# A change to a kernel

A Trainium2 kernel in raw Bass. Each change is traced through the code before it is run; then its result is given, and at the end why.

## The inputs

From the reference program:

~~~python
kernel_name = 'mk_conv_seq_d2_conv_nchw256_8379a1'
_drawn_inputs = setup_inputs
def setup_inputs(seed: int = 0):
    np.random.seed(seed)
    _w = jnp.asarray
    def _rec_inputs():
        import jax
        import jax.numpy as jnp
        _gk = jax.random.key(seed)
        x = -0.0002928 + 1 * jax.random.normal(jax.random.fold_in(_gk, 1), (4, 256, 64, 64), jnp.float32)
        return x
    x = _rec_inputs()
    def _L0_conv_setup():
        import jax, jax.numpy as jnp
        import numpy as np
        from jax import lax
        B, C, H, W = (4, 256, 64, 64)
        DN = ('NCHW', 'OIHW', 'NCHW')
        key = jax.random.key(seed)
        k1, k2, k3, k4, k5 = jax.random.split(key, 5)
        x = jax.random.normal(k1, (B, C, H, W), dtype=jnp.float32)
        w1 = jax.random.normal(k2, (128, C, 7, 7), dtype=jnp.float32) * 0.02
        b1 = jax.random.normal(k3, (128,), dtype=jnp.float32) * 0.02
        w2 = jax.random.normal(k4, (49, 128, 1, 1), dtype=jnp.float32) * 0.02
        b2 = jax.random.normal(k5, (49,), dtype=jnp.float32) * 0.02
        return {'x': x, 'w1': w1, 'b1': b1, 'w2': w2, 'b2': b2}
    _L0_conv_all = _L0_conv_setup()
    _L0_conv_in = {k: v for k, v in _L0_conv_all.items() if k in ('w1', 'b1', 'w2', 'b2', )}
    del _L0_conv_all
    def _L1_conv_setup():
        import jax, jax.numpy as jnp
        import numpy as np
        LN_EPS = 1e-05
        key = jax.random.key(seed)
        k0, k1, k2, k3, k4 = jax.random.split(key, 5)
        B_, F_, H_, T_ = (8, 256, 64, 512)
        S = 32
        x = jax.random.normal(k0, (B_, F_, H_, T_), dtype=jnp.float32)
        A = 0.1 * jax.random.normal(k1, (S, S), dtype=jnp.float32)
        Bvec = 0.1 * jax.random.normal(k2, (S,), dtype=jnp.float32)
        Cmat = 0.1 * jax.random.normal(k3, (S, F_), dtype=jnp.float32)
        D = 0.1 * jax.random.normal(k4, (F_,), dtype=jnp.float32)
        ln_w = jnp.ones((F_,), dtype=jnp.float32)
        ln_b = jnp.zeros((F_,), dtype=jnp.float32)
        return {'x': x, 'A': A, 'Bvec': Bvec, 'Cmat': Cmat, 'D': D, 'ln_w': ln_w, 'ln_b': ln_b}
    _L1_conv_all = _L1_conv_setup()
    _L1_conv_in = {k: v for k, v in _L1_conv_all.items() if k in ('A', 'Bvec', 'Cmat', 'D', 'ln_w', 'ln_b', )}
    del _L1_conv_all
    return {
        "x": x,
        "L0_conv_w1": _L0_conv_in["w1"],
        "L0_conv_b1": _L0_conv_in["b1"],
        "L0_conv_w2": _L0_conv_in["w2"],
        "L0_conv_b2": _L0_conv_in["b2"],
        "L1_conv_A": _L1_conv_in["A"],
        "L1_conv_Bvec": _L1_conv_in["Bvec"],
        "L1_conv_Cmat": _L1_conv_in["Cmat"],
        "L1_conv_D": _L1_conv_in["D"],
        "L1_conv_ln_w": _L1_conv_in["ln_w"],
        "L1_conv_ln_b": _L1_conv_in["ln_b"],
    }
def setup_inputs(seed=0):
    import zlib
    import numpy as np
    out = dict(_drawn_inputs(seed))
    spreads = {'L1_conv_ln_w': (1.0, 0.2), 'L1_conv_ln_b': (0.0, 0.1)}
    factors = {'L0_conv_b1': 8.0, 'L0_conv_b2': 3.067}
    for name, (base, spread) in spreads.items():
        noise = np.random.default_rng([zlib.crc32(name.encode()), seed]).standard_normal(out[name].shape)
        drawn = base * np.exp(spread * noise) if base else spread * noise
        out[name] = jnp.asarray(drawn.astype(out[name].dtype))
    for name, factor in factors.items():
        out[name] = (out[name] * factor).astype(out[name].dtype)
    return out
~~~

## The kernel

This version passes the check below. Parts that the changes do not touch are left out, as marked.

~~~python
from contextlib import ExitStack
import concourse.bass as bass
from concourse import mybir
F32 = mybir.dt.float32
F16 = mybir.dt.float16
U32 = mybir.dt.uint32
ALU = mybir.AluOpType
ACT = mybir.ActivationFunctionType
AX = mybir.AxisListType.X
ABSMAX = bass.bass_isa.ReduceOp.absmax
P = 128
BATCH, CH, HEIGHT, WIDTH = 4, 256, 64, 64
HALVES = CH // P
MID = 128
K7 = 7
TAPS = K7 * K7
ROWS, COLS = HEIGHT // 2, WIDTH // 2
PAD = 3
PROWS, PCOLS = ROWS + 2 * PAD, COLS + 2 * PAD
TILE_ROWS = ROWS // 2
VROWS = TILE_ROWS + 2
UNITS = BATCH * 2
STREAMS = 4 * 2 * K7 + K7
DIRECT = 4 * 2 * K7
TILES = 2 * (ROWS // 4)
BROWS = 4 + 2 * PAD
BANK = 512
LO = 64
STATE = 32
LN_EPS = 1e-5
SEL_TAPS = ((0, 7), (3, 7), (2, 7), (1, 7), (0, 6), (0, 5), (0, 4))
SEL_AT = PAD * COLS + COLS - 1 - PAD
ATT_SCALE = 4096.0
# ... lines 34 to 39 stand in the diff
    with ExitStack() as ctx:
        def sb(name, shape, dt=F32):
            return ctx.enter_context(nc.sbuf_tensor(name, shape, dt))
        def sem(name):
            return ctx.enter_context(nc.semaphore(name))
        xv = x.rearrange("b (h p) (r e) w -> b e h p r w", p=P, e=2)
        ov = out.rearrange("b (h p) (r e) w -> b e h p r w", p=P, e=2)
        id32 = sb("id32", [P, P])
        id16 = sb("id16", [P, P], F16)
        sel = sb("sel", [P, len(SEL_TAPS), (BROWS + 4) * COLS], F16)
        ones = sb("ones", [P, P])
        eps = sb("eps", [P, 1])
        W = sb("W", [P, 2, HALVES, STREAMS, TAPS], F16)
        bias = sb("bias", [P, 1])
        winv = sb("winv", [P, 1])
        yc = sb("yc", [P, HALVES, WIDTH])
        dcol = sb("dcol", [P, HALVES])
        lnw = sb("lnw", [P, HALVES])
        lnb = sb("lnb", [P, HALVES])
        raw = sb("raw", [P, 2, HALVES, PROWS, WIDTH])
        X = sb("X", [P, 2, HALVES, 2, ROWS, PCOLS], F16)
        V = sb("V", [P, 2, 2, HALVES, 2, VROWS, PCOLS], F16)
        raw_in = [sem("raw_in_even"), sem("raw_in_odd")]
        T = sb("T", [P, 2, VROWS, WIDTH])
# ... lines 64 to 66 left out
        with ExitStack() as early:
            def tmp(name, shape, dt=F32):
                return early.enter_context(nc.sbuf_tensor(name, shape, dt))
            def ptmp(name, shape):
                return early.enter_context(nc.psum_tensor(name, shape, F32))
            w1raw = tmp("w1raw", [P, HALVES, P * TAPS])
            wc = tmp("wc", [P, HALVES, K7, K7 * TAPS])
            ut = tmp("ut", [P, HALVES, 2, 2, K7 * TAPS])
            w2raw = tmp("w2raw", [TAPS, MID])
            w2t = tmp("w2t", [MID, MID])
            b1col = tmp("b1col", [MID, 1])
            b2col = tmp("b2col", [P, 1])
            wmax = tmp("wmax", [P, HALVES * K7 + 1])
            wall = tmp("wall", [P, 1])
            wsc = tmp("wsc", [P, 6])
            powA = tmp("powA", [STATE, 2, 2, STATE])
            states = tmp("states", [STATE, WIDTH])
            cm = tmp("cm", [STATE, CH])
            pst = ptmp("pst", [P, 2, BANK])
            pcomp = ptmp("pcomp", [P, 3, 2 * BANK])
        HL = sb("HL", [P, 16, P], F16)
        AT = sb("AT", [P, 2, ROWS + 12, COLS], F16)
        Z = sb("Z", [P, TILE_ROWS, 2, COLS])
        E = sb("E", [P, 16, TAPS])
        st = sb("st", [P, 4, 16])
        XT = sb("XT", [P, 2, TILES, HALVES, P], F16)
        band = sb("band", [P, 2, TILES, BROWS, COLS], F16)
        tg = sb("tg", [P, HALVES, 16, WIDTH])
        o = sb("o", [P, 2, HALVES, 16, WIDTH])
        chs = sb("chs", [P, 2 * BANK])
        rs = sb("rs", [P, 2 * BANK])
        ms = ctx.enter_context(nc.psum_tensor("ms", [P, 2, BANK], F32))
        cv = ctx.enter_context(nc.psum_tensor("cv", [P, 2, BANK], F32))
# ... lines 100 to 106 stand in the diff
        s_comp, s_wcp, s_wmax, s_wall = sem("composite_ready"), sem("composite_copied"), sem("wmax_steps"), sem("wmax_all")
        s_wscale, s_u = sem("wscale_steps"), sem("row_transform_steps")
        w_high, w_low = sem("w_high"), sem("w_low")
        s_bsum, s_bias = sem("bias_summed"), sem("bias_steps")
        s_at, s_pow, s_powc = sem("a_turned"), sem("powers_ready"), sem("powers_copied")
        s_yc, s_ycc = sem("yc_ready"), sem("yc_copied")
        late_cleared = sem("late_cleared")
        cv_zeroed = sem("cv_zeroed")
        amax_part, amax_all, scale_steps = sem("amax_part"), sem("amax_all"), sem("scale_steps")
        xhi, xlo = sem("x_high"), sem("x_low")
        tsum, vhi, vlo = sem("transform_sum"), sem("v_high"), sem("v_low")
        conv_done, z_evac = sem("conv_phase_done"), sem("logits_added")
        lt_ready, soft, exp_done = sem("logits_turned"), sem("softmax_steps"), sem("exp_done")
        hl_hi, ht_ready, at_copy = sem("att_high"), sem("att_turned"), sem("att_copied")
        sel_done, bhi, blo = sem("band_spread"), sem("band_high"), sem("band_low")
        y_done, t_made, gelu_done, o_made = sem("y_done"), sem("t_made"), sem("gelu_done"), sem("o_made")
        os_made, mean_done, d_made = sem("os_made"), sem("mean_done"), sem("centred")
        sq_made, ss_made, var_done = sem("squared"), sem("ss_made"), sem("var_done")
        ln_done, rstd, normed, affine = sem("ln_done"), sem("rstd"), sem("normed"), sem("affine_done")
        out_dma = sem("out_dma")
        xt_done, xt_high, xt_low = sem("x_turned"), sem("x_turned_high"), sem("x_turned_low")
        def weight_parts():
            for part, u in ((0, 0), (4, 3), (3, 2), (1, None), (2, None)):
                for h in range(HALVES):
                    if part == 4:
                        yield (h, DIRECT, K7, wc[:, h, u, :], 3)
                    elif u is None:
                        yield (h, 14 * part, 14, ut[:, h, part - 1], 4)
                    else:
                        yield (h, 14 * part, 14, wc[:, h, u:u + 5:4, :], 3)
# ... lines 137 to 142 left out
        column = lambda a: a.rearrange("(p o) -> p o", o=1)
        block = ctx.enter_context(nc.Block())
        @block.sync
        def _(sp):
# ... lines 147 to 160 left out
            sp.dma_start(w2raw[:, :], w2.rearrange("k m a b -> k (m a b)")).then_inc(s_w2, 16)
            for h in range(HALVES):
                sp.dma_start(w1raw[:, h, :],
                             w1.rearrange("m (h c) a b -> h m (c a b)", h=HALVES)[h]).then_inc(s_w1[h], 16)
# ... lines 165 to 173 left out
        def _(pool):
# ... lines 175 to 177 left out
            def unit(n, par, tail=True, prep=True):
                if tail:
                    m = n - 1
                    for q in range(2):
# ... lines 182 to 184 left out
                        nc.gpsimd.tensor_tensor(chs[:, :], o[:, q, 0].rearrange("p r w -> p (r w)"),
                                                o[:, q, 1].rearrange("p r w -> p (r w)"), ALU.add).then_inc(os_made, 1)
                        pool.wait_ge(sq_made, 4 * m + 2 * q + 2)
                        pool.wait_ge(mean_done, 2 * m + q + 1)
                        nc.gpsimd.tensor_tensor(chs[:, :], tg[:, 0].rearrange("p r w -> p (r w)"),
                                                tg[:, 1].rearrange("p r w -> p (r w)"), ALU.add).then_inc(ss_made, 1)
                if prep:
# ... lines 192 to 194 left out
            def constants():
                for n, t in enumerate((id32, id16)):
# ... lines 197 to 202 left out
                for slot in range(2):
                    for r in (0, PAD + ROWS):
                        nc.gpsimd.memset(raw[:, slot, :, r:r + PAD, :], 0.0).then_inc(s_border, 1)
                for c in (0, PAD + COLS):
                    nc.gpsimd.memset(X[:].rearrange("p l h w r c -> p (l h w r) c")[:, :, c:c + PAD],
                                     0.0).then_inc(s_border, 1)
                    nc.gpsimd.memset(V[:].rearrange("p s l h w r c -> p (s l h w r) c")[:, :, c:c + PAD],
                                     0.0).then_inc(s_border, 1)
                nc.gpsimd.memset(sel[:, :, :], 0.0).then_inc(s_sel, 1)
                for n, base in enumerate((0, -LO)):
                    pool.wait_ge(s_sel, 7 * n + 1)
                    for s, (v0, v1) in enumerate(SEL_TAPS):
                        v = sel[:, s, SEL_AT:SEL_AT + K7 * COLS].rearrange("p (u c) -> p u c", u=K7)[:, :, v0:v1]
                        nc.gpsimd.affine_select(out=v, in_=v, compare_op=ALU.not_equal, fill=1.0, base=base - v0,
                                                pattern=[[-K7, K7], [-1, v1 - v0]],
                                                channel_multiplier=1).then_inc(s_sel, 1)
            constants()
            pool.wait_ge(s_wmax, HALVES * K7 + 1)
            nc.gpsimd.partition_all_reduce(wall[:, :], wmax[:, HALVES * K7:], P, ABSMAX).then_inc(s_wall, 1)
# ... lines 222 to 225 left out
            unit(7, 1, prep=False)
            unit(8, 0, prep=False)
        @block.tensor
        def _(pe):
            def conv(n, first, last, warm=True):
                n_zero = not warm
                for step in range(first, last):
# ... lines 233 to 242 left out
                    if j < 28:
                        h, s = j // 14, j % 14
                        g, v, slot = s // K7, s % K7, p % 2
                        stream = 14 * TRANSFORM[p] + s
                        mov = lambda l, w: V[:, slot, l, h, w, 2 * g:2 * g + TILE_ROWS, v:v + COLS]
                    else:
                        if j == 28:
                            pe.wait_ge(xlo, 2 * n + 2)
                        h, v = (j - 28) // K7, (j - 28) % K7
                        stream = DIRECT + v
                        mov = lambda l, w: X[:, l, h, w, p:ROWS:2, v:v + COLS]
                    for k, (wl, xl) in enumerate(((0, 0), (0, 1), (1, 0))):
                        for w in range(2):
                            ins = pe.matmul(cv[LO * w:LO * w + TAPS, p % 2, :], W[:, wl, h, stream, :], mov(xl, w),
                                            start=(j == 0 and k == 0),
                                            stop=(j == PHASE_STEPS[p] - 1 and k == 2))
                    if j == PHASE_STEPS[p] - 1:
                        ins.then_inc(conv_done, 1)
            def turn_logits(m):
                pe.wait_ge(z_evac, 6 * m + 6)
                for t in range(8):
                    ins = pe.transpose(ms[:, t // 4, (t % 4) * P:(t % 4 + 1) * P],
                                       Z[:, 2 * t:2 * t + 2].rearrange("p a e c -> p (a e c)"), id32[:, :])
# ... lines 266 to 319 left out
            def turn_x(n, par, g, warm=True):
# ... lines 321 to 324 left out
                for t in range(2):
                    for h in range(HALVES):
# ... lines 327 to 329 left out
                        ins = pe.transpose(wk[:, g % 4, c:c + P], rows[:, w:4 * WIDTH:2], id32[:, :])
                ins.then_inc(xt_done, 1)
            def unit(n, par):
# ... lines 333 to 339 left out
                    conv(n, (17, 20)[r > 0] + 2 * max(r - 1, 0), 20 + 2 * r)
                    spread(m, r)
                for y in range(8):
                    conv(n, (38, 42)[y > 0] + 2 * max(y - 1, 0), 42 + 2 * y)
                    apply(m, y)
                conv(n, 56, MEAN_0)
                mean(m, 0)
                conv(n, MEAN_0, VARIANCE_0)
                variance(m, 0)
                conv(n, VARIANCE_0, MEAN_1)
                mean(m, 1)
                conv(n, MEAN_1, VARIANCE_1)
                variance(m, 1)
                conv(n, VARIANCE_1, 84)
                for g in range(8):
                    conv(n, (84, 88)[g > 0] + 2 * max(g - 1, 0), 88 + 2 * g)
# ... lines 356 to 398 stand in the diff
            conv(0, 42, 84, warm=False)
            for g in range(8):
                turn_x(0, 0, g, warm=False)
            conv(0, 84, 140, warm=False)
            pe.wait_ge(s_sel, 15)
            pe.wait_ge(s_const, 2)
            with nc.tensor.Fori(0, UNITS // 2 - 1) as i:
                unit(2 * i + 1, 1)
                unit(2 * i + 2, 0)
            unit(UNITS - 1, 1)
            m = UNITS - 1
            turn_logits(m)
            turn_attention(m, 0)
            turn_attention(m, 1)
            for r in range(BROWS):
                spread(m, r)
# ... lines 415 to 420 left out
        def _(act):
            def v_high(n, par, p, cold=False):
                if not (cold and p < 2):
                    act.wait_ge(conv_done, 4 * n + p - 1)
                for h in range(HALVES):
                    act.wait_ge(tsum, 8 * n + 2 * p + h + 1)
                    nc.scalar.activation(V[:, p % 2, 0, h, :, :, PAD:PAD + COLS],
                                         T[:, h].rearrange("p r (c w) -> p w r c", w=2), ACT.Identity,
                                         scale=sc[:, par, 3:4]).then_inc(vhi, 1)
            def x_high(n, par):
                for h in range(HALVES):
                    nc.scalar.activation(X[:, 0, h, :, :, PAD:PAD + COLS],
                                         raw[:, par, h, PAD:PAD + ROWS, :].rearrange("p r (c w) -> p w r c", w=2),
                                         ACT.Identity, scale=sc[:, par, 3:4]).then_inc(xhi, 1)
# ... lines 435 to 439 left out
            def softmax(m):
# ... lines 441 to 443 left out
                nc.scalar.copy(HL[:, :, 0:TAPS], E[:, :, :]).then_inc(hl_hi, 1)
# ... lines 445 to 459 left out
            def squares(m, q):
                act.wait_ge(o_made, 8 * m + 8)
                if q:
                    act.wait_ge(ss_made, 2 * m + 1)
                for h in range(HALVES):
                    act.wait_ge(d_made, 4 * m + 2 * q + h + 1)
                    nc.scalar.activation(tg[:, h], o[:, q, h], ACT.Square).then_inc(sq_made, 1)
            def finish(m, q):
                if q == 0:
                    act.preload_act_table_set("natural_log_exp_and_others")
                act.wait_ge(var_done, 2 * m + q + 1)
                nc.scalar.activation(rs[:, :], ms[:].rearrange("p a b -> p (a b)"), ACT.Ln,
                                     bias=eps[:, :]).then_inc(ln_done, 1)
                act.wait_ge(ln_done, 2 * m + q + 1)
                nc.scalar.activation(rs[:, :], rs[:, :], ACT.Exp, scale=-0.5).then_inc(rstd, 1)
                for h in range(HALVES):
# ... lines 476 to 487 stand in the diff
                turned_attention(m)
                if conv:
                    v_high(n, par, 1)
                band_high(m)
                gelus(m)
                squares(m, 0)
                if conv:
                    v_high(n, par, 2)
                finish(m, 0)
                squares(m, 1)
                finish(m, 1)
                if conv:
                    turned_x(n, par)
                    v_high(n, par, 3)
                if nxt:
                    prep(n + 1, 1 - par)
            def weights_high(first, last):
                for h, s0, k, src, scale in list(weight_parts())[first:last]:
                    nc.scalar.activation(weight_set(0, h, s0, k), src, ACT.Identity,
                                         scale=wsc[:, scale:scale + 1]).then_inc(w_high, 1)
# ... lines 508 to 528 stand in the diff
            v_high(0, 0, 3)
            prep(1, 1)
            act.wait_ge(late_cleared, 2)
            act.preload_act_table_set("natural_log_exp_and_others")
            with nc.scalar.Fori(0, UNITS // 2 - 1) as i:
                unit(2 * i + 1, 1)
                unit(2 * i + 2, 0)
            unit(7, 1, nxt=False)
# ... lines 537 to 549 stand in the diff
                    nc.vector.scalar_tensor_tensor(
                        out=V[:, p % 2, 1, h, :, :, PAD:PAD + COLS], in0=T[:, h].rearrange("p r (c w) -> p w r c", w=2),
                        scalar=sc[:, par, 3:4], in1=V[:, p % 2, 0, h, :, :, PAD:PAD + COLS],
                        op0=ALU.mult, op1=ALU.subtract).then_inc(vlo, 1)
            def x_low(n, par):
                for h in range(HALVES):
                    dve.wait_ge(xhi, 2 * n + h + 1)
                    nc.vector.scalar_tensor_tensor(
                        out=X[:, 1, h, :, :, PAD:PAD + COLS],
                        in0=raw[:, par, h, PAD:PAD + ROWS, :].rearrange("p r (c w) -> p w r c", w=2),
                        scalar=sc[:, par, 3:4], in1=X[:, 0, h, :, :, PAD:PAD + COLS],
                        op0=ALU.mult, op1=ALU.subtract).then_inc(xlo, 1)
            def scales(n, par, part=0):
                if part != 2:
                    dve.wait_ge(raw_in[par], 16 * (n - par) + 32)
                    for h in range(HALVES):
                        nc.vector.tensor_reduce(amx[:, par, h:h + 1],
                                                raw[:, par, h, PAD:PAD + ROWS, :].rearrange("p r w -> p (r w)"), AX,
                                                ALU.max, apply_absolute_value=True).then_inc(amax_part, 1)
                if part == 1:
                    return
                dve.wait_ge(amax_all, n + 1)
                s = lambda c, k=1: sc[:, par, c:c + k]
                nc.vector.tensor_scalar(s(0), aall[:, par, 0:1], aall[:, par, 1:2], 1e-30, ALU.max,
                                        ALU.max).then_inc(scale_steps, 1)
                dve.wait_ge(scale_steps, 8 * n + 1)
                nc.vector.tensor_scalar(s(1).bitcast(U32), s(0).bitcast(U32), 0x7F800000, None,
                                        ALU.bitwise_and).then_inc(scale_steps, 1)
                dve.wait_ge(scale_steps, 8 * n + 2)
                nc.vector.reciprocal(s(2), s(1)).then_inc(scale_steps, 1)
                nc.vector.tensor_scalar(s(4), s(1), winv[:, :], 2.0 ** -13, ALU.mult, ALU.mult).then_inc(scale_steps, 1)
                nc.vector.tensor_scalar(s(6), s(1), 2.0 ** -13 / ATT_SCALE, None, ALU.mult).then_inc(scale_steps, 1)
                dve.wait_ge(scale_steps, 8 * n + 5)
                nc.vector.tensor_scalar(s(3), s(2), 2.0 ** 13, None, ALU.mult).then_inc(scale_steps, 1)
                nc.vector.tensor_scalar(s(5), s(4), -1.0, None, ALU.mult).then_inc(scale_steps, 1)
                nc.vector.tensor_scalar(s(7, 2), dcol[:, :], s(6), None, ALU.mult).then_inc(scale_steps, 1)
                dve.wait_ge(scale_steps, 8 * n + 8)
# ... lines 587 to 592 left out
            def add_logits(n, par, p, turned=True):
                dve.wait_ge(conv_done, 4 * n + p + 1)
                src = cv[:, p % 2, :].rearrange("p (r c) -> p r c", c=COLS)
                if p < 2:
                    if p == 0 and turned:
                        dve.wait_ge(lt_ready, n)
                    nc.vector.tensor_scalar(Z[:, :, p, :], src, sc[:, par, 4:5], bias[:, :], ALU.mult,
                                            ALU.add).then_inc(z_evac, 1)
                else:
                    dve.wait_ge(z_evac, 6 * n + (2, 4)[p - 2])
                    for e in range(2):
                        k = 5 if p == 3 and e == 1 else 4
                        nc.vector.scalar_tensor_tensor(out=Z[:, :, e, :], in0=src, scalar=sc[:, par, k:k + 1],
                                                       in1=Z[:, :, e, :], op0=ALU.mult, op1=ALU.add).then_inc(z_evac, 1)
            def softmax(m):
                dve.wait_ge(lt_ready, m + 1)
                logits = ms[:].rearrange("p b (i k) -> p (b i) k", k=LO)[:, :, 0:TAPS]
                wide = lambda c: st[:, c, :].unsqueeze(2).broadcast_to([P, 16, TAPS])
                nc.vector.tensor_reduce(st[:, 0, :], logits, AX, ALU.max).then_inc(soft, 1)
# ... lines 612 to 614 left out
                nc.vector.tensor_reduce(st[:, 1, :], E[:, :, :], AX, ALU.add).then_inc(soft, 1)
# ... lines 616 to 622 left out
                nc.vector.tensor_tensor(HL[:, :, LO:LO + TAPS], E[:, :, :], HL[:, :, 0:TAPS],
# ... lines 624 to 629 left out
            def outputs(m, par, q):
                for h in range(HALVES):
                    for w in range(2):
                        y = 4 * q + 2 * h + w
                        dve.wait_ge(y_done, 8 * m + y + 1)
                        nc.vector.scalar_tensor_tensor(
                            out=tg[:, h, :, w:WIDTH:2], in0=wk[:, y % 4, :].rearrange("p (r c) -> p r c", c=COLS),
                            scalar=sc[:, par, 7 + h:8 + h],
                            in1=yc[:, h, w:WIDTH:2].unsqueeze(1).broadcast_to([P, 16, COLS]),
                            op0=ALU.mult, op1=ALU.add).then_inc(t_made, 1)
                for h in range(HALVES):
                    dve.wait_ge(gelu_done, 4 * m + 2 * q + h + 1)
                    for w in range(2):
                        y = 4 * q + 2 * h + w
                        nc.vector.scalar_tensor_tensor(
                            out=o[:, q, h, :, w:WIDTH:2], in0=wk[:, y % 4, :].rearrange("p (r c) -> p r c", c=COLS),
                            scalar=sc[:, par, 6:7], in1=tg[:, h, :, w:WIDTH:2],
                            op0=ALU.mult, op1=ALU.add).then_inc(o_made, 1)
                dve.wait_ge(o_made, 8 * m + 4 * q + 4)
            flat = lambda a: a.rearrange("p r w -> p (r w)")
            def centre(m, q):
                dve.wait_ge(mean_done, 2 * m + q + 1)
                dve.wait_ge(os_made, 2 * m + q + 1)
                for h in range(HALVES):
                    nc.vector.tensor_tensor(flat(o[:, q, h]), flat(o[:, q, h]), ms[:].rearrange("p a b -> p (a b)"),
                                            ALU.subtract).then_inc(d_made, 1)
            def normalise(m, q):
                dve.wait_ge(rstd, 2 * m + q + 1)
                dve.wait_ge(sq_made, 4 * m + 2 * q + 2)
# ... lines 659 to 667 stand in the diff
                softmax(m)
                if conv:
                    v_low(n, par, 1)
                band_low(m)
                if conv:
                    add_logits(n, par, 0)
                outputs(m, 1 - par, 0)
                outputs(m, 1 - par, 1)
                centre(m, 0)
                if conv:
                    v_low(n, par, 2)
                normalise(m, 0)
                centre(m, 1)
                normalise(m, 1)
                if conv:
                    add_logits(n, par, 1)
                    turned_x_low(n, par)
                    v_low(n, par, 3)
                if nxt:
                    scales(n + 1, 1 - par)
                if conv:
                    add_logits(n, par, 2)
                if nxt:
# ... lines 691 to 719 stand in the diff
                nc.vector.tensor_tensor(ut[:, h, 1], ut[:, h, 1], wc[:, h, 1:6:4, :], ALU.subtract).then_inc(s_u, 1)
            def weight_scales():
                dve.wait_ge(s_wall, 1)
                nc.vector.tensor_scalar(wsc[:, 0:1], wall[:, :], 1e-30, None, ALU.max).then_inc(s_wscale, 1)
                dve.wait_ge(s_wscale, 1)
                nc.vector.tensor_scalar(wsc[:, 1:2].bitcast(U32), wsc[:, 0:1].bitcast(U32), 0x7F800000, None,
                                        ALU.bitwise_and).then_inc(s_wscale, 1)
                dve.wait_ge(s_wscale, 2)
                nc.vector.reciprocal(wsc[:, 2:3], wsc[:, 1:2]).then_inc(s_wscale, 1)
                nc.vector.tensor_scalar(winv[:, :], wsc[:, 1:2], 2.0 ** -13, None, ALU.mult).then_inc(s_wscale, 1)
                dve.wait_ge(s_wscale, 4)
                nc.vector.tensor_scalar(wsc[:, 3:4], wsc[:, 2:3], 2.0 ** 13, None, ALU.mult).then_inc(s_wscale, 1)
                nc.vector.tensor_scalar(wsc[:, 4:5], wsc[:, 2:3], 2.0 ** 12, None, ALU.mult).then_inc(s_wscale, 1)
                dve.wait_ge(s_wscale, 6)
            def weights_low(first, last):
                for n, (h, s0, k, src, scale) in list(enumerate(weight_parts()))[first:last]:
                    dve.wait_ge(w_high, n + 1)
                    nc.vector.scalar_tensor_tensor(out=weight_set(1, h, s0, k), in0=src, scalar=wsc[:, scale:scale + 1],
                                                   in1=weight_set(0, h, s0, k), op0=ALU.mult,
                                                   op1=ALU.subtract).then_inc(w_low, 1)
            nc.vector.memset(b2col[:, :], 0.0).then_inc(s_b2z, 1)
            nc.vector.memset(w2t[:, :], 0.0).then_inc(s_w2z, 1)
# ... lines 742 to 772 stand in the diff
            add_logits(0, 0, 1)
            turned_x_low(0, 0)
            v_low(0, 0, 3)
            scales(1, 1)
            add_logits(0, 0, 2)
            prep(1, 1)
            with nc.vector.Fori(0, UNITS // 2 - 1) as i:
                unit(2 * i + 1, 1)
                unit(2 * i + 2, 0)
            unit(7, 1, nxt=False)
            unit(8, 0, conv=False, nxt=False)
_INS = ["x", "L0_conv_w1", "L0_conv_b1", "L0_conv_w2", "L0_conv_b2", "L1_conv_A", "L1_conv_Bvec", "L1_conv_Cmat",
        "L1_conv_D", "L1_conv_ln_w", "L1_conv_ln_b"]
_OUT = (BATCH, CH, HEIGHT, WIDTH)
def kernel(**inputs):
    import numpy as _np
# ... lines 789 to 800 left out
~~~

## The check

Each version is built for the chip and then run in the instruction-level simulator with its race detector on. The run must end, and the outputs must be finite and agree with the reference within bounds. A version can fail by a data race, a semaphore race, a deadlock, NaN or inf, wrong values, a read of memory that it has not written, or a refusal by the build. The simulator fills memory that was never written with NaN and refuses most reads of bytes that still belong to an earlier tile. The race detector takes semaphore waits and drains, with what follows from them, as order. Queue order serves between TensorE's matmuls and transposes, except in the row-tile case below; on another engine it does not order a compute instruction's write after an earlier compute instruction's read, whatever the distance. It also counts as data races, when nothing orders them, two engines on one PSUM bank and 32-partition quadrant, reads included; two matmuls from different row tiles of one tiling mode into one bank and quadrant; and two Pool instructions in which different Q7 cores both read or both write the same 16 partitions, the cores being counted from each operand's start partition. A wait on an engine's compute instruction covers its earlier compute instructions. Most reads of SBUF or PSUM bytes last written under another tensor's name are refused, padding included.

## Change 1, to the kernel above

~~~diff
--- before.py
+++ after.py
@@ -34,6 +34,7 @@
 TRANSFORM = (0, 3, 1, 2)
 PHASE_STEPS = (42, 42, 28, 28)
 PHASE_START = (0, 42, 84, 112)
+SCAN_STEPS = 6
 MEAN_0, VARIANCE_0, MEAN_1, VARIANCE_1 = 58, 69, 72, 83
 ROW_PAIRS = {0: (0, 2, ALU.subtract), 1: (1, 2, ALU.add), 2: (2, 1, ALU.subtract), 3: (3, 1, ALU.subtract)}
 def conv_seq_kernel(nc, x, w1, b1, w2, b2, A, Bvec, Cmat, D, ln_w, ln_b, out):
@@ -100,7 +101,7 @@
         wk = ctx.enter_context(nc.psum_tensor("wk", [P, 4, BANK], F32))
         ms16 = ms[:].bitcast(F16)
         s_w1 = [sem("w1_in_0"), sem("w1_in_1")]
-        s_w2, s_scan_in, s_small = sem("w2_in"), sem("scan_in"), sem("small_in")
+        s_w2, s_scan_in, s_bias_in, s_small = sem("w2_in"), sem("scan_in"), sem("biases_in"), sem("small_in")
         s_ident, s_sel, s_const, s_border = sem("ident_set"), sem("select_set"), sem("constants_set"), sem("borders_set")
         s_b2z, s_w2z = sem("b2_cleared"), sem("w2t_cleared")
         s_w2t, s_w2s = sem("w2_turned"), sem("w2t_copied")
@@ -356,43 +357,44 @@
                     turn_x(n, par, g)
                 conv(n, 102, 140)
                 pe.wait_ge(ln_done, 2 * n)
-            def scan_states():
-                pe.wait_ge(s_scan_in, 48)
-                pe.transpose(pst[0:STATE, 0, 0:STATE], powA[:, 0, 0, :], id32[0:STATE, 0:STATE]).then_inc(s_at, 1)
-                for j in range(6):
-                    n = 1 << j
-                    pe.wait_ge(s_powc, 3 * j + 1)
-                    pe.matmul(pst[0:STATE, 0, 0:n], powA[:, j % 2, 1, :], states[:, 0:n], start=True, stop=True)
-                    pe.matmul(pst[0:STATE, 0, 64:96], powA[:, j % 2, 1, :], powA[:, j % 2, 0, :],
-                              start=True, stop=True)
-                    pe.matmul(pst[0:STATE, 0, 128:160], powA[:, j % 2, 0, :], powA[:, j % 2, 1, :],
-                              start=True, stop=True).then_inc(s_pow, 1)
-                pe.wait_ge(s_powc, 19)
-                for h in range(HALVES):
-                    last = pe.matmul(pst[:, 0, h * WIDTH:(h + 1) * WIDTH], cm[:, h * P:(h + 1) * P], states[:, :],
+            def scan_step(j):
+                n = 1 << j
+                pe.wait_ge(s_powc, 3 * j + 1)
+                pe.matmul(pst[0:STATE, 0, 0:n], powA[:, j % 2, 1, :], states[:, 0:n], start=True, stop=True)
+                pe.matmul(pst[0:STATE, 0, 64:96], powA[:, j % 2, 1, :], powA[:, j % 2, 0, :], start=True, stop=True)
+                pe.matmul(pst[0:STATE, 0, 128:160], powA[:, j % 2, 0, :], powA[:, j % 2, 1, :],
+                          start=True, stop=True).then_inc(s_pow, 1)
+            def composite(g):
+                h, u = g // K7, g % K7
+                if u == 0:
+                    pe.wait_ge(s_w1[h], 16)
+                if g >= 3:
+                    pe.wait_ge(s_wcp, g - 2)
+                w1h = w1raw[:, h, :].rearrange("m (c t) -> m t c", t=TAPS)
+                for v in range(K7):
+                    last = pe.matmul(pcomp[:, g % 3, v * P:(v + 1) * P], w1h[:, u * K7 + v, :], w2t[:, :],
                                      start=True, stop=True)
-                last.then_inc(s_yc, 1)
-            def composite():
-                for g in range(HALVES * K7):
-                    h, u = g // K7, g % K7
-                    if u == 0:
-                        pe.wait_ge(s_w1[h], 16)
-                    if g >= 3:
-                        pe.wait_ge(s_wcp, g - 2)
-                    w1h = w1raw[:, h, :].rearrange("m (c t) -> m t c", t=TAPS)
-                    for v in range(K7):
-                        last = pe.matmul(pcomp[:, g % 3, v * P:(v + 1) * P], w1h[:, u * K7 + v, :], w2t[:, :],
-                                         start=True, stop=True)
-                    last.then_inc(s_comp, 1)
+                last.then_inc(s_comp, 1)
             pe.wait_ge(s_ident, 2)
             pe.wait_ge(s_w2, 16)
             pe.transpose(pst[:, 1, 0:TAPS], w2raw[:, :], id32[0:TAPS, 0:TAPS]).then_inc(s_w2t, 1)
-            scan_states()
             pe.wait_ge(s_w2s, 1)
-            pe.wait_ge(s_small, 16 * 9)
+            for g in range(K7):
+                composite(g)
+            pe.wait_ge(s_scan_in, 48)
+            pe.transpose(pst[0:STATE, 0, 0:STATE], powA[:, 0, 0, :], id32[0:STATE, 0:STATE]).then_inc(s_at, 1)
+            for g in range(K7, 2 * K7):
+                composite(g)
+                if g - K7 < SCAN_STEPS:
+                    scan_step(g - K7)
+            pe.wait_ge(s_powc, 3 * SCAN_STEPS + 1)
+            for h in range(HALVES):
+                last = pe.matmul(pst[:, 0, h * WIDTH:(h + 1) * WIDTH], cm[:, h * P:(h + 1) * P], states[:, :],
+                                 start=True, stop=True)
+            last.then_inc(s_yc, 1)
+            pe.wait_ge(s_bias_in, 48)
             pe.matmul(pst[0:TAPS, 1, 0:1], w2t[:, 0:TAPS], b1col[:, :], start=True, stop=True)
             pe.matmul(pst[LO:LO + TAPS, 1, 0:1], w2t[:, 0:TAPS], b1col[:, :], start=True, stop=True).then_inc(s_bsum, 1)
-            composite()
             pe.wait_ge(s_border, 8)
             pe.wait_ge(cv_zeroed, 1)
             conv(0, 0, 42, warm=False)
@@ -476,12 +478,11 @@
                     act.wait_ge(normed, 4 * m + 2 * q + h + 1)
                     nc.scalar.activation(o[:, q, h], o[:, q, h], ACT.Identity, bias=lnb[:, h:h + 1],
                                          scale=lnw[:, h:h + 1]).then_inc(affine, 1)
-            def prep(n, par, cold=False):
+            def prep(n, par):
                 act.wait_ge(scale_steps, 8 * n + 8)
-                if not cold:
-                    act.wait_ge(conv_done, 4 * n - 2)
+                act.wait_ge(conv_done, 4 * n - 2)
                 x_high(n, par)
-                v_high(n, par, 0, cold)
+                v_high(n, par, 0)
             def unit(n, par, conv=True, nxt=True):
                 m = n - 1
                 softmax(m)
@@ -508,21 +509,24 @@
             act.dma_start(powA[:, 0, 0, :], A).then_inc(s_scan_in, 16)
             act.dma_start(states[:, 0:1], column(Bvec)).then_inc(s_scan_in, 16)
             act.dma_start(cm[:, :], Cmat).then_inc(s_scan_in, 16)
-            act.dma_start(b1col[:, :], column(b1)).then_inc(s_small, 16)
+            act.dma_start(b1col[:, :], column(b1)).then_inc(s_bias_in, 16)
             act.wait_ge(s_b2z, 1)
             for p0 in (0, LO):
-                act.dma_start(b2col[p0:p0 + TAPS, :], column(b2)).then_inc(s_small, 16)
+                act.dma_start(b2col[p0:p0 + TAPS, :], column(b2)).then_inc(s_bias_in, 16)
             for dst, src in ((dcol, D), (lnw, ln_w), (lnb, ln_b)):
                 for h in range(HALVES):
                     act.dma_start(dst[:, h:h + 1], column(src[h * P:(h + 1) * P])).then_inc(s_small, 16)
-            act.wait_ge(s_small, 16 * 9)
+            act.wait_ge(s_wscale, 6)
+            weights_high(0, 2)
+            act.wait_ge(scale_steps, 8)
+            v_high(0, 0, 0, cold=True)
+            x_high(0, 0)
+            weights_high(2, 4)
             act.wait_ge(s_const, 2)
-            act.wait_ge(s_wscale, 6)
-            weights_high(0, 4)
-            prep(0, 0, cold=True)
+            act.wait_ge(s_small, 16 * 6)
             act.wait_ge(s_u, 6)
+            v_high(0, 0, 1, cold=True)
             weights_high(4, 10)
-            v_high(0, 0, 1, cold=True)
             v_high(0, 0, 2)
             act.wait_ge(w_low, 10)
             turned_x(0, 0)
@@ -537,13 +541,17 @@
             unit(8, 0, conv=False, nxt=False)
         @block.vector
         def _(dve):
-            def v_low(n, par, p, cold=False):
+            def v_low(n, par, p):
+                transform(n, par, p)
+                v_parts(n, par, p)
+            def transform(n, par, p, cold=False):
                 r0, r1, op = ROW_PAIRS[TRANSFORM[p]]
                 for h in range(HALVES):
                     if not (cold and p == 0):
                         dve.wait_ge(vlo, 8 * n + 2 * p + h - 1)
                     nc.vector.tensor_tensor(T[:, h], raw[:, par, h, r0:r0 + 2 * VROWS - 1:2, :],
                                             raw[:, par, h, r1:r1 + 2 * VROWS - 1:2, :], op).then_inc(tsum, 1)
+            def v_parts(n, par, p):
                 for h in range(HALVES):
                     dve.wait_ge(vhi, 8 * n + 2 * p + h + 1)
                     dve.wait_ge(tsum, 8 * n + 2 * p + h + 1)
@@ -659,9 +667,9 @@
                 for h in range(HALVES):
                     dve.wait_ge(d_made, 4 * m + 2 * q + h + 1)
                     nc.vector.tensor_tensor(flat(o[:, q, h]), flat(o[:, q, h]), rs[:, :], ALU.mult).then_inc(normed, 1)
-            def prep(n, par, cold=False):
+            def prep(n, par):
                 x_low(n, par)
-                v_low(n, par, 0, cold)
+                v_low(n, par, 0)
             def unit(n, par, conv=True, nxt=True):
                 m = n - 1
                 add_logits(m, 1 - par, 3)
@@ -691,29 +699,24 @@
                     prep(n + 1, 1 - par)
                 dve.wait_ge(out_dma, 64 * n)
                 dve.wait_ge(ss_made, 2 * n)
-            def scan_copies():
-                dve.wait_ge(s_at, 1)
-                nc.vector.tensor_copy(powA[:, 0, 1, :], pst[0:STATE, 0, 0:STATE]).then_inc(s_powc, 1)
-                for j in range(6):
-                    n = 1 << j
-                    dve.wait_ge(s_pow, j + 1)
-                    nc.vector.tensor_scalar(states[:, n:2 * n], pst[0:STATE, 0, 0:n], states[:, n - 1:n], None,
-                                            ALU.add).then_inc(s_powc, 1)
-                    nc.vector.tensor_copy(powA[:, (j + 1) % 2, 0, :], pst[0:STATE, 0, 64:96]).then_inc(s_powc, 1)
-                    nc.vector.tensor_copy(powA[:, (j + 1) % 2, 1, :], pst[0:STATE, 0, 128:160]).then_inc(s_powc, 1)
-                    dve.wait_ge(s_powc, 3 * j + 4)
-                dve.wait_ge(s_yc, 1)
-                nc.vector.tensor_copy(yc[:, :, :], pst[:, 0, 0:HALVES * WIDTH].rearrange(
-                    "p (h w) -> p h w", h=HALVES)).then_inc(s_ycc, 1)
-            def composite_copies(h):
-                for g in range(h * K7, h * K7 + K7):
-                    dve.wait_ge(s_comp, g + 1)
-                    nc.vector.tensor_copy(wc[:, h, g % K7, :].rearrange("p (v k) -> p v k", v=K7),
-                                          pcomp[:, g % 3, 0:K7 * P].rearrange("p (v k) -> p v k", v=K7)[:, :, 0:TAPS]
-                                          ).then_inc(s_wcp, 1)
-                    dve.wait_ge(s_wcp, g + 1)
-                    nc.vector.tensor_reduce(wmax[:, g:g + 1], wc[:, h, g % K7, :], AX, ALU.max,
-                                            apply_absolute_value=True).then_inc(s_wmax, 1)
+            def scan_copies(j):
+                n = 1 << j
+                dve.wait_ge(s_pow, j + 1)
+                nc.vector.tensor_scalar(states[:, n:2 * n], pst[0:STATE, 0, 0:n], states[:, n - 1:n], None,
+                                        ALU.add).then_inc(s_powc, 1)
+                nc.vector.tensor_copy(powA[:, (j + 1) % 2, 0, :], pst[0:STATE, 0, 64:96]).then_inc(s_powc, 1)
+                nc.vector.tensor_copy(powA[:, (j + 1) % 2, 1, :], pst[0:STATE, 0, 128:160]).then_inc(s_powc, 1)
+                dve.wait_ge(s_powc, 3 * j + 4)
+            def composite_copy(g):
+                h, u = g // K7, g % K7
+                dve.wait_ge(s_comp, g + 1)
+                nc.vector.tensor_copy(wc[:, h, u, :].rearrange("p (v k) -> p v k", v=K7),
+                                      pcomp[:, g % 3, 0:K7 * P].rearrange("p (v k) -> p v k", v=K7)[:, :, 0:TAPS]
+                                      ).then_inc(s_wcp, 1)
+                dve.wait_ge(s_wcp, g + 1)
+                nc.vector.tensor_reduce(wmax[:, g:g + 1], wc[:, h, u, :], AX, ALU.max,
+                                        apply_absolute_value=True).then_inc(s_wmax, 1)
+            def row_transform(h):
                 nc.vector.tensor_tensor(ut[:, h, 1], wc[:, h, 0:5:4, :], wc[:, h, 2:7:4, :], ALU.add).then_inc(s_u, 1)
                 dve.wait_ge(s_u, 3 * h + 1)
                 nc.vector.tensor_tensor(ut[:, h, 0], ut[:, h, 1], wc[:, h, 1:6:4, :], ALU.add).then_inc(s_u, 1)
@@ -742,31 +745,46 @@
             dve.wait_ge(s_w2z, 1)
             dve.wait_ge(s_w2t, 1)
             nc.vector.tensor_copy(w2t[:, 0:TAPS], pst[:, 1, 0:TAPS]).then_inc(s_w2s, 1)
-            scan_copies()
+            for g in range(K7):
+                composite_copy(g)
+            dve.wait_ge(s_at, 1)
+            nc.vector.tensor_copy(powA[:, 0, 1, :], pst[0:STATE, 0, 0:STATE]).then_inc(s_powc, 1)
+            for g in range(K7, 2 * K7):
+                composite_copy(g)
+                if g - K7 < SCAN_STEPS:
+                    scan_copies(g - K7)
+                if g == 2 * K7 - 3:
+                    scales(0, 0, part=1)
+                if g == 2 * K7 - 2:
+                    nc.vector.memset(cv[:].rearrange("p a b -> p (a b)"), 0.0).then_inc(cv_zeroed, 1)
+            dve.wait_ge(s_wmax, HALVES * K7)
+            nc.vector.tensor_reduce(wmax[:, HALVES * K7:], wmax[:, 0:HALVES * K7], AX, ALU.max).then_inc(s_wmax, 1)
+            transform(0, 0, 0, cold=True)
+            weight_scales()
+            scales(0, 0, part=2)
+            weights_low(0, 2)
+            dve.wait_ge(s_border, 8)
+            v_parts(0, 0, 0)
+            x_low(0, 0)
+            weights_low(2, 4)
+            row_transform(0)
+            row_transform(1)
+            dve.wait_ge(s_yc, 1)
+            nc.vector.tensor_copy(yc[:, :, :], pst[:, 0, 0:HALVES * WIDTH].rearrange(
+                "p (h w) -> p h w", h=HALVES)).then_inc(s_ycc, 1)
             dve.wait_ge(s_bsum, 1)
-            dve.wait_ge(s_small, 16 * 9)
             nc.vector.tensor_copy(bias[:, :], b2col[:, :]).then_inc(s_bias, 1)
             dve.wait_ge(s_bias, 1)
             for p0 in (0, LO):
                 nc.vector.tensor_tensor(bias[p0:p0 + TAPS, :], b2col[p0:p0 + TAPS, :], pst[p0:p0 + TAPS, 1, 0:1],
                                         ALU.add).then_inc(s_bias, 1)
-            composite_copies(0)
-            composite_copies(1)
-            dve.wait_ge(s_wmax, HALVES * K7)
-            nc.vector.tensor_reduce(wmax[:, HALVES * K7:], wmax[:, 0:HALVES * K7], AX, ALU.max).then_inc(s_wmax, 1)
-            scales(0, 0, part=1)
-            nc.vector.memset(cv[:].rearrange("p a b -> p (a b)"), 0.0).then_inc(cv_zeroed, 1)
-            weight_scales()
-            scales(0, 0, part=2)
-            weights_low(0, 4)
-            dve.wait_ge(s_border, 8)
-            prep(0, 0, cold=True)
+            transform(0, 0, 1)
+            v_parts(0, 0, 1)
             weights_low(4, 10)
             dve.wait_ge(w_low, 10)
             nc.vector.memset(HL[:].rearrange("p i k -> p (i k)").bitcast(U32), 0).then_inc(late_cleared, 1)
             nc.vector.memset(AT[:].rearrange("p w r c -> p (w r c)").bitcast(U32), 0).then_inc(late_cleared, 1)
             dve.wait_ge(late_cleared, 2)
-            v_low(0, 0, 1)
             dve.wait_ge(s_bias, 3)
             add_logits(0, 0, 0, turned=False)
             v_low(0, 0, 2)
~~~

### Trace

1. The hunks, in order.
 - `SCAN_STEPS = 6`, a constant.
 - New semaphore `s_bias_in`, split from `s_small`.
 - PE: `scan_states` and `composite` become per-step functions. Composites 0..6 come first, then the turn of A, then composites 7..13 interleaved with scan steps, then the yc and bias matmuls. Touches `pst`, `pcomp`, `s_at`, `s_pow`, `s_yc`, `s_bsum`; the PE wait on `s_small` goes.
 - ACT `prep`: `cold` dropped.
 - ACT prologue: b1 and b2 loads signal `s_bias_in`; `s_small` drops to 16*6; weights 0..1, V high, X high, weights 2..3 are reordered; `v_high(0,0,1)` moves before weights 4..9.
 - DVE: `v_low` splits into `transform` and `v_parts`; `prep` loses `cold`.
 - DVE: `scan_copies(j)`, `composite_copy(g)`, `row_transform(h)`.
 - DVE prologue: interleaved. `scales part=1` and the `cv` memset move into the loop, the first `transform` moves up, and `dve.wait_ge(s_small, 16 * 9)` goes.

2. PE/DVE handshake for composites. PE `composite(g)` waits `s_wcp >= g - 2` from g=3; DVE `composite_copy(g)` waits `s_comp >= g + 1`. For g=0..2 there is no wait. At g=3, slot 0 is reused after `s_wcp` 1. At g=6, `s_wcp` 4 is needed. The DVE runs copies 0..6 and needs only `s_comp` 7, so PE passes into `s_at`. At g=13, slot 1 needs `s_wcp` 11, which copy 10 gives. No cycle.

3. Scan interleave. After `s_at` 1 the DVE copies `powA[:, 0, 1]`, so `s_powc` is 1. PE runs composite(7), then `scan_step(0)` waiting `s_powc` 1, with `s_pow` becoming 1. The DVE does copy(7), then `scan_copies(0)`, raising `s_powc` to 4. `scan_step(1)` waits 4. At j=3 the wait is 10, and at j=5 it is 16, after which the DVE reaches 19. The yc matmuls wait 3*6+1 = 19. Each PE write of `pst` bank 0 follows the DVE reads it must follow. The writes `powA[:, (j+1)%2]` follow PE's reads of step j-1 through `s_pow`. This closes.

4. Does the `cv` memset at g == 12 meet PE's composite(13)? `pst` (2 banks) and `pcomp` (3 slots of 2 banks) fill the eight banks. The later `ms`, `cv`, `wk` need 2, 2 and 4. If laid out in the printed order, `cv` is `pcomp` slot 0. Slot 0 serves g = 0, 3, 6, 9, 12; g=13 uses slot 1. Copy 12 has been waited for with `dve.wait_ge(s_wcp, g + 1)`, and `s_comp` 13 covers PE's writes. The banks differ, so there is no conflict.

5. The bias path. `b1col` and both parts of `b2col` are three DMAs of 16: 48. PE waits `s_bias_in` 48 before the bias matmuls, and the DVE waits `s_bsum` before reading `b2col`, so the landing is covered through PE. `pst` bank 1 was last read by the DVE for `w2t`, and `s_w2s` has been waited for. Closes.

6. The first transform. The DVE now runs `transform(0, 0, 0, cold=True)` before `dve.wait_ge(s_border, 8)`. `ROW_PAIRS[0]` is (0, 2, subtract). The first operand reads raw rows 0, 2, ..., 34 and the second 2, 4, ..., 36. Pool writes the border rows: `raw[:, slot, :, r:r + PAD, :]` with r = 0 and 35, that is rows 0..2 and 35..37. Rows 0, 2 and 36 are read from Pool's memsets.
 Which earlier DVE wait covers them? `s_wall` would, being a later Pool instruction, but it is waited for in `weight_scales()`, the next call. `s_at`, `s_pow` and `s_comp` come from PE, which so far has waited on `s_ident`, `s_w2`, `s_w1`, `s_scan_in`, `s_w2s` and DVE counters; its own `pe.wait_ge(s_border, 8)` stands later. `s_ident` belongs to the identities, and the border memsets follow them in Pool's code. The only other source is `raw_in[0]`, whose SP lines are left out. On the printed lines this read is unordered with the memsets.

7. Who orders the `dcol` read? `scales` ends with `nc.vector.tensor_scalar(s(7, 2), dcol[:, :], s(6), ...)`. `dcol` is filled by `act.dma_start(dst[:, h:h + 1], ...).then_inc(s_small, 16)`. Formerly the DVE passed `dve.wait_ge(s_small, 16 * 9)` before `scales(0, 0, part=2)`. That line is removed, and no printed DVE line waits on `s_small` now.
 Is there a transitive path? PE no longer waits on it. ACT does, `act.wait_ge(s_small, 16 * 6)`, but after `act.wait_ge(scale_steps, 8)`, and the `dcol` product is itself one of those eight increments. So ACT's wait follows the read. `s_wall` and `amax_all` come from Pool; its printed prologue shows no `s_small`, and the lines around 222 to 225 are left out. `s_bias_in` is awaited by PE before `s_bsum`, which the DVE reads after the scales. The DMA write and the DVE read have no order.

8. Would the read find unwritten memory instead? The six small loads are issued once `s_b2z` arrives, at the start. The read comes after both `w1` loads (128 x 128 x 49 fp32, about 3.2 MB each), fourteen composites and the Pool reductions. By the DMA page's figures (about 2 µs fixed per transfer) `dcol` is in place long before. The value is right in time; only the order is missing. The same holds for the border memsets, which Pool's printed code issues early.

9. ACT/DVE order in the cold part. ACT: `w_high` 1,2; `vhi` 1,2; `xhi` 1,2; `w_high` 3,4; `s_u` 6; `vhi` 3,4; `w_high` 5..10. DVE: tsum 1,2; weights_low 0,1; v_parts 0 (`vhi` 1,2); x_low; weights_low 2,3; row transforms (`s_u` 6); `transform(0,0,1)` waiting `vlo` 1,2; v_parts 1; weights_low 4..9. Each of these waits is fed by something earlier on the other queue or on the same one, so there is no cycle. `T` is overwritten for p=1 only after `vhi` 1,2 and `vlo` 1,2.

10. `scales(0,0,part=1)` at g=11 waits `raw_in[0]` 32, the DMA of the interior rows it reads. `amax_part` rises earlier than before; Pool still handles `wall` first. Nothing printed blocks.

11. Weighing. Deadlock, PSUM banks and scan counts close. Two reads lost their order: raw border rows in the first `transform` (met first, with SP's hidden lines as the sole possible cover) and `dcol` in `scales(0,0,part=2)`, where the removed `s_small` wait leaves the DMA write unordered. The data would be right in time, so the race detector is what should stop the run: a data race is forecast.

Verdict before the run: it fails with a data race (chance of passing: 4 in 100).

### Result

The version failed with a data race.

~~~text
RaceCondition: Single-core race (core 0)
READ(raw) without proper synchronization with prior op WRITE(raw) which is Pool instruction #12, but this READ is only synchronized with Pool instructions through #7.
Prior Instruction I-168 :  PL Memset out=[dt.float32@raw_set:[[9728, 128], [2432, 2], [1, 192]]] mode=Const constant=0  update:S[borders_set]++1
Current Instruction I-6906 : DVE TensorTensor out=[dt.float32@T_set:[[2304, 128], [1, 1152]]] in=[dt.float32@raw_set:[[9728, 128], [128, 18], [1, 64]], dt.float32@raw_set+128:[[9728, 128], [128, 18], [1, 64]]] op=AluOpType.subtract  update:S[transform_sum]++1
~~~

## Trying a fix

Step 6 found it: Pool's #12 is the slot 0, r = 0 border memset of `raw`, while the DVE subtract is ordered only through Pool's #7. The `s_border` wait must precede `transform(0, 0, 0, cold=True)`. Step 7's `dcol` read is the same slip and needs an `s_small` wait.

~~~diff
--- before.py
+++ after.py
@@ -760,9 +760,10 @@
             dve.wait_ge(s_wmax, HALVES * K7)
             nc.vector.tensor_reduce(wmax[:, HALVES * K7:], wmax[:, 0:HALVES * K7], AX, ALU.max).then_inc(s_wmax, 1)
+            dve.wait_ge(s_border, 8)
             transform(0, 0, 0, cold=True)
             weight_scales()
+            dve.wait_ge(s_small, 16 * 6)
             scales(0, 0, part=2)
             weights_low(0, 2)
-            dve.wait_ge(s_border, 8)
             v_parts(0, 0, 0)
             x_low(0, 0)
~~~

All eight border memsets raise `s_border`, so 8 covers both operands' border rows. Six DMAs of 16 raise `s_small` to 96, covering both `dcol` columns. Neither wait should block: the memsets precede the `s_wmax` wait in Pool's code, and ACT issues the loads before its scale waits. The printed orders of `T`, `pst` and `cv` close; a race resting on left-out lines or on the memory layout remains the main risk. Chance of passing: 86 in 100.

The patched version passed the check.

The run confirms that the check accepts both waits together; neither was run alone, so the `s_small` wait is not proven by itself, and the patched version was not run on a chip. The patch cures the fault. Both waits are wider than the reads need: `transform(0, 0, 0, cold=True)` also waits for the borders of `X`, `V` and `raw` slot 1, and `scales(0, 0, part=2)` also for the loads of `lnw` and `lnb`. The change's interleaving stays.

## Why change 1 failed

The deciding rule, that a read of data written by another engine must be ordered after the write by waits or drains, directly or through other engines, comes from the check's text. Before the change the first subtraction ran inside `prep(0, 0, cold=True)`, behind `dve.wait_ge(s_border, 8)`.

On a chip the order is equally missing, since the Trainium skill's overview calls the engines independent and unsynced access a real hazard. The memsets are issued early, so harm is unclear; not run.

The trace in hindsight. The forecast of a data race was right, and by the reported cause: step 6 decided it. The result settles that step's open doubt: the left-out SP lines give no cover, since the order reaches only Pool #7.

Step 7's unordered `dcol` read is not named by the message, which reports one race alone, and no run shows that race by itself.

Step 7 rested in part on left-out Pool lines. Step 8's timing is an estimate, and step 10's word that Pool handles `wall` first leans on left-out lines.

To carry over. When a prologue is reordered and a function split, list for each half what it reads, including border rows set by another engine, and check that a wait for those bytes, its own or one that reaches it through another engine, still stands before it. When a shared DMA semaphore is split or a wait dropped, check that every buffer it used to cover is still ordered some way.
